# A change to a kernel

A Trainium2 kernel in raw Bass. Each change is traced through the code before it is run; then its result is given, and at the end why.

## The inputs

From the reference program:

~~~python
kernel_name = 'mk_decoder_postln_d1_seqx_r8_73bae4'
~~~

The reference program's inputs, by name, type and shape:

~~~text
x: float32 [8, 56, 128]
ctx_768: float32 [8, 1500, 96]
L0_attn_Wq: float32 [128, 128]
L0_attn_Wk: float32 [128, 128]
L0_attn_Wv: float32 [128, 128]
L0_attn_Wo: float32 [128, 128]
L0_attn_bo: float32 [128]
L0_attn_proj: float32 [16, 32, 8]
L0_xattn_Wq: float32 [128, 1024]
L0_xattn_Wk: float32 [96, 1024]
L0_xattn_Wv: float32 [96, 1024]
L0_xattn_Wo: float32 [1024, 128]
L0_xattn_bo: float32 [128]
L0_ffn_w_gate: int32 [384, 128]
L0_ffn_w_up: int32 [384, 128]
L0_ffn_w_down: int32 [128, 384]
~~~

## The kernel

This version passes the check below. Parts that the changes do not touch are left out, as marked.

~~~python
from contextlib import ExitStack
import concourse.bass as bass
from concourse import mybir
F32 = mybir.dt.float32
F32R = mybir.dt.float32r
I32 = mybir.dt.int32
ALU = mybir.AluOpType
ACT = mybir.ActivationFunctionType
AX = mybir.AxisListType
B, S, D = 8, 56, 128
SLOT = 64
PAIRS = B // 2
H = 16
DK = D // H
M = 32
G = 4
HG = H // G
KVW = HG * DK + HG
SELF_EPS = 1e-6
C, NCTX = 96, 1500
KT, KP = 12, 125
XD = 64
Q = H * S
QH = Q // 2
QT = Q // 128
KC = NCTX // 3
TU = 4
TW = NCTX // TU
HID = 384
HC = HID // 128
LN_EPS = 1e-5
SUM_P = 112
MAXES = [(j, c) for c in range(3) for j in range(QT)]
# ... lines 34 to 49 left out
PREP_SLOTS = 26
OUT_SLOTS = 6
def program(nc, x, ctx_in, sWq, sWk, sWv, sWo, sbo, proj, xWq, xWk, xWv, xWo, xbo, w_gate, w_up, w_down, out):
    with ExitStack() as stack:
        def sb(name, shape, dt=F32):
            return stack.enter_context(nc.sbuf_tensor(name, shape, dt))
        def ps(name, shape):
            return stack.enter_context(nc.psum_tensor(name, shape, F32))
        def sem(name):
            return stack.enter_context(nc.semaphore(name))
# ... lines 60 to 65 left out
        sbo_sb = sb("sbo_sb", [128, D])
# ... lines 67 to 69 left out
        ffn_int = sb("ffn_int", [128, 3, HC, 128], I32)
        ffn_nat = sb("ffn_nat", [128, 3, HC, 128])
        ffnT = sb("ffnT", [128, 3, HC, 128])
        x_sb = sb("x_sb", [128, PAIRS, D])
# ... lines 74 to 85 left out
        x1 = sb("x1", [128, PAIRS, D])
        x1b = sb("x1b", [128, PAIRS, D])
        x1T = sb("x1T", [128, 512])
# ... lines 89 to 109 left out
        def early(name, shape, dt=F32):
            return setup_only.enter_context(nc.sbuf_tensor(name, shape, dt))
# ... lines 112 to 117 left out
        phi = early("phi", [128, 2, PAIRS, H, M])
        kv = early("kv", [128, PAIRS, G, 2, KVW])
        phiqT = early("phiqT", [128, PAIRS, G, 128])
# ... lines 121 to 127 left out
        xT = early("xT", [128, 512])
# ... lines 129 to 150 left out
        PR = range(PAIRS)
        XW = [(n, j) for n in (0, 1) for j in PR]
        AB = [(i, par) for i in range(2) for par in range(2)]
        def xw(n, j):
            return ("xw", (n, j)), "dve"
        def wt(w, i):
            return ("wT", (w, i)), "act"
        def of_heads(name, i, par):
            return (name, (i, par)), "act"
        def act_(name, i):
            return (name, i), "act"
        def dve_(name, i):
            return (name, i), "dve"
        FILLS = ([("xT", "dve"), ("wT_kq", "dve"), ("kT", "dve"), ("projT", "act"), ("qT", "dve"), xw(0, 0),
# ... lines 165 to 175 left out
        FILL_AT = {name: i for i, (name, _) in enumerate(FILLS)}
        ACT_SETUP = (["projT", "square0", "square1", ("exp", (0, 0)), "wT_vo", "v0", "v", ("exp", (0, 1)),
# ... lines 178 to 186 left out
        def numerator_steps(j):
            return [("den0", j), ("den", j), ("rden", j), ("num0", j), ("num", j)]
        def residual_steps(j):
            return [("self", j), ("stats", j), ("aggr", j)]
        DVE_SETUP = (["xT", "wT_kq", "kT", "qT"]
                     + [s for i in range(2) for s in (("fmax", XW[i]), ("norm", i), ("shift", XW[i]), ("xw", XW[i]))]
                     + ["xbias"]
                     + [s for n in XW[2:4] for s in (("fmax", n), ("shift", n), ("xw", n))]
                     + [s for i in range(4) for s in (("eps", XW[i]), ("fmax", XW[4 + i]), ("shift", XW[4 + i]),
                                                      ("xw", XW[4 + i]))]
                     + [s for j in PR for s in (("kv", j), ("eps", (1, j)))]
                     + numerator_steps(0) + numerator_steps(1) + numerator_steps(2)
                     + residual_steps(0) + ["ve0"] + numerator_steps(3) + residual_steps(1)
                     + [("x1", 0)] + residual_steps(2) + [("x1T", 0)] + [("ffn", i) for i in range(3)]
                     + ["q0_hi1"] + residual_steps(3)
                     + ["ve"] + [("x1", j) for j in PR[1:]] + ["x1b"])
        POOL_SETUP = (["x_zero", "ident0", "ident", "wide_zero", "norm0", "norm1", "norm2", "mask0", "v_zero",
                       "minus_half"] + [("wide", hl) for hl in range(HG)] + [("mask", hl) for hl in range(HG)]
                      + [("ones", 0), ("ones", 1), "unorm_zero", "ones_nat0", "ones0", "rstd0", "rstd", "ones_nat1", "ones1"])
        setup = {"act": sem("act_setup"), "dve": sem("dve_setup"), "pool": sem("pool_setup"), "pe": sem("pe_setup")}
        ORDER = {"act": ACT_SETUP, "dve": DVE_SETUP, "pool": POOL_SETUP, "pe": [n for n, _ in FILLS]}
        COUNT = {e: {n: i + 1 for i, n in enumerate(names)} for e, names in ORDER.items()}
        said = {e: 0 for e in ORDER}
        def done(engine, ins, name):
            assert ORDER[engine][said[engine]] == name, (engine, name, ORDER[engine][said[engine]])
            said[engine] += 1
            ins.then_inc(setup[engine], 1)
        def after(eng, engine, name):
            eng.wait_ge(setup[engine], COUNT[engine][name])
        x_landed = sem("x_landed")
# ... lines 217 to 220 left out
        bias_landed = sem("bias_landed")
        xvo_landed = sem("xvo_landed")
        ffn_landed = sem("ffn_landed")
# ... lines 224 to 236 left out
        nat_ready = sem("nat_ready")
# ... lines 238 to 253 left out
        OUT_STEPS = ["y2", "stats", "aggr", "ve", "x2", "x2T", "silu", "hid", "y3", "stats3", "aggr3", "ve3", "x3"]
        def out_step(pair, name):
            return len(OUT_STEPS) * pair + OUT_STEPS.index(name) + 1
        def ring_base(b, par):
            pairs_out = 0 if isinstance(b, int) and b == 0 else None
            if pairs_out is None:
                if isinstance(b, int):
                    pairs_out = (b - 1) // 2
                    return PREP_SLOTS * (b + 1) + OUT_SLOTS * pairs_out
                k = b[1]
                return PREP_SLOTS * (2 * k + (1 if par else 2)) + PREP_SLOTS + OUT_SLOTS * k
            return PREP_SLOTS
        block = stack.enter_context(nc.Block())
        def slots(plan):
            n, number = 0, {}
            for at in sorted(plan):
                number[at] = n
                n += 2 if plan[at][0] == "down" else 1
            return number
        def sequence_loop(eng, work):
            work(0, 0, PREP_SLOTS, True, None, 1)
            with eng.Fori(0, 3) as k:
                per = 2 * PREP_SLOTS + OUT_SLOTS
                work(2 * k + 1, 1, per * k + 2 * PREP_SLOTS, True, None, k + 2)
                work(2 * k + 2, 0, per * k + 3 * PREP_SLOTS, True, k, k + 2)
            work(B - 1, 1, 3 * (2 * PREP_SLOTS + OUT_SLOTS) + 2 * PREP_SLOTS, False, None, None)
        LAST_BASE = 3 * (2 * PREP_SLOTS + OUT_SLOTS) + 2 * PREP_SLOTS
        FINAL = ["out", "x2T", "gate", "up", "down"]
        def wait(eng, s, value):
            if isinstance(value, int) and value <= 0:
                return
            eng.wait_ge(s, value)
# ... lines 286 to 288 left out
        def _(sp):
            after(sp, "pool", "x_zero")
            for par in range(2):
                sp.dma_start(x_sb[SLOT * par:SLOT * par + S, :, :],
                             x.rearrange("(j p) i d -> p i j d", p=2)[par]).then_inc(x_landed, 16)
            sp.dma_start(w_self[:, 2, :], sWv).then_inc(wvo_landed, 16)
            sp.dma_start(w_self[:, 3, :], sWo).then_inc(wvo_landed, 16)
            sp.dma_start(wv_nat[:], xWv).then_inc(xvo_landed, 16)
            sp.dma_start(wo_nat[:], xWo.rearrange("(n p) d -> p n d", p=128)).then_inc(xvo_landed, 16)
            for dst, bias in ((sbo_sb, sbo), (xbo_sb, xbo)):
                sp.dma_start(dst[:], bias.rearrange("(a d) -> a d", a=1).broadcast_to([128, D])).then_inc(bias_landed, 16)
            for b in range(2):
                sp.dma_start(ctx_nat[:, b], ctx_in[b].rearrange("(p t) c -> p t c", t=KT)).then_inc(ctx_landed[b], 16)
            sp.dma_start(ffn_int[:, 0], w_gate.rearrange("(c p) d -> p c d", p=128)).then_inc(ffn_landed, 16)
            sp.dma_start(ffn_int[:, 1], w_up.rearrange("(c p) d -> p c d", p=128)).then_inc(ffn_landed, 16)
            sp.dma_start(ffn_int[:, 2], w_down.rearrange("p (c h) -> p c h", c=HC)).then_inc(ffn_landed, 16)
            def place_maxima(par):
                sp.dma_start(q_hi[par][C:C + 1, :].rearrange("a (j q) -> a j q", j=QT).bitcast(F32),
                             max_row[:, :].bitcast(F32)).then_inc(maxrow_landed, 16)
            def work(b, par, load):
                if load:
                    wait(sp, cthi_ready, TU * (b + 1))
                    wait(sp, nat_ready, b + 1)
                    src = ctx_in[b + 2].rearrange("(p t) c -> p t c", t=KT)
                    sp.dma_start(ctx_nat[:, par], src).then_inc(ctx_landed[par], 16)
# ... lines 314 to 336 left out
        def _(pool):
# ... lines 338 to 371 left out
            done("pool", pool.memset(u_norm[:], 0.0), "unorm_zero")
            pool.memset(cn_hi[0][:, :, C:C + 1].bitcast(F32), 1.0)
            done("pool", pool.memset(cn_lo[0][:, :, C:C + 1].bitcast(F32), 0.0), "ones_nat0")
            after(pool, "pool", "ones_nat0")
            done("pool", pool.memset(ct_hi[0][C:C + 1, :].bitcast(F32), 1.0), "ones0")
            after(pool, "pool", "ones0")
            def split_queries(b, par):
                pool.wait_ge(qhi_ready, b + 1)
                if isinstance(b, int) and b == 0:
                    after(pool, "act", ("q0", 1))
                pool.sem_inc(pool_waited, 1)
                pool.tensor_tensor(q_lo[par][:], q_all[:, b, :], q_hi[par][0:C, :].bitcast(F32),
                                   ALU.subtract).then_inc(qlo_ready, 1)
            def split_context(b, par):
                pool.wait_ge(ctx_landed[par], 16 * landing(b, par))
                pool.wait_ge(nathi_ready, b + 1)
                pool.sem_inc(pool_waited, 1)
                pool.tensor_tensor(cn_lo[par][:, :, 0:C], ctx_nat[:, par], cn_hi[par][:, :, 0:C].bitcast(F32),
                                   ALU.subtract).then_inc(nat_ready, 1)
            def normalize(b, par):
                pool.wait_ge(rrow_landed, 16 * (b + 1))
                pool.sem_inc(pool_waited, 1)
                pool.partition_broadcast(rsum_all[:], rsum_row[0:1, :], C).then_inc(rall_ready, 1)
                pool.wait_ge(rall_ready, b + 1)
                pool.sem_inc(pool_waited, 1)
                pool.tensor_tensor(u_norm[:, :, par, 0:S], u[0:C, :].rearrange("c (h i) -> c h i", h=H),
                                   rsum_all[:].rearrange("c (h i) -> c h i", h=H), ALU.mult).then_inc(unorm_ready, 1)
            def rstd(pair, n, step):
                pool.wait_ge(out_steps, out_step(pair, step))
                pool.tensor_tensor(rstd2[:], ve2[:], minus_half[:, 0:1], ALU.pow).then_inc(rstd_ready, 1)
            def landing(b, par):
                if isinstance(b, int):
                    return b // 2 + 1
                return landing_of[0]
            landing_of = [None]
            split_context(0, 0)
            pool.wait_ge(nat_ready, 1)
            after(pool, "dve", "ve0")
            done("pool", pool.tensor_tensor(rstd1[:, 0:1], ve1[:, 0:1], minus_half[:, 0:1], ALU.pow), "rstd0")
            after(pool, "dve", "ve")
            done("pool", pool.tensor_tensor(rstd1[:, 1:], ve1[:, 1:], minus_half[:, 1:], ALU.pow), "rstd")
            after(pool, "pool", "rstd")
            split_queries(0, 0)
            pool.memset(cn_hi[1][:, :, C:C + 1].bitcast(F32), 1.0)
            done("pool", pool.memset(cn_lo[1][:, :, C:C + 1].bitcast(F32), 0.0), "ones_nat1")
            after(pool, "pool", "ones_nat1")
            pool.wait_ge(qlo_ready, 1)
            done("pool", pool.memset(ct_hi[1][C:C + 1, :].bitcast(F32), 1.0), "ones1")
            after(pool, "pool", "ones1")
# ... lines 421 to 436 left out
        def _(act):
# ... lines 438 to 441 left out
            act.dma_start(wk_nat[:], xWk).then_inc(xqk_landed, 16)
            def evacuate(dst, name, src, step=None, scale=1.0):
                after(act, "pe", name)
                done("act", act.activation(dst, src, ACT.Copy, scale=scale), step or name)
            def bank(name):
                return banks[FILL_AT[name] % len(banks)]
            evacuate(projT[:], "projT", bank("projT"))
# ... lines 449 to 451 left out
            def exp_features(n, j):
                after(act, "dve", ("xw", (n, j)))
                done("act", act.activation(phi[:, n, j], phi[:, n, j], ACT.Exp), ("exp", (n, j)))
# ... lines 455 to 461 left out
            def weight_copy(w, i):
                dst = {"q": wqT, "k": wkT, "v": wvT}[w]
                width = D if w == "q" else C
                src = bank(("wT", (w, i)))[:, 0:4 * width].rearrange("p (n c) -> p n c", n=4)
                evacuate(dst[:, 4 * i:4 * i + 4, :], ("wT", (w, i)), src)
            def qk_copy(i, par):
                dst = wqk[:, 8 * i:8 * i + 8, :].rearrange("p (n two) c -> p two n c", two=2)[:, par]
                src = bank(("wqk", (i, par)))[:, 0:4 * C].rearrange("p (n c) -> p n c", n=4)
                evacuate(dst, ("wqk", (i, par)), src, scale=float(XD) ** -0.5)
            def vo_copy(i, par):
                dst = wvo[:, 8 * i:8 * i + 8, :].rearrange("p (n two) d -> p two n d", two=2)[:, par]
                src = bank(("wvo", (i, par)))[0:C, :].rearrange("p (n d) -> p n d", n=4)
                evacuate(dst, ("wvo", (i, par)), src)
            def context_hi(b, par, slot, unit):
                act.wait_ge(mx_filled, slot + 1)
                act.activation(ct_hi[par][0:C, TW * unit:TW * unit + TW], mx[unit % 2][0:C, 0:TW],
                               ACT.Copy).then_inc(cthi_ready, 1)
            def context_rows_hi(b, par, landed):
                act.wait_ge(ctx_landed[par], 16 * landed)
                wait(act, pv_done, KT * (b - 1))
                act.activation(cn_hi[par][:, :, 0:C], ctx_nat[:, par], ACT.Copy).then_inc(nathi_ready, 1)
            def collect(b):
                act.wait_ge(pv_done, KT * (b + 1))
                wait(act, unorm_ready, b)
                for half in range(2):
                    act.activation(u[:, QH * half:QH * half + QH], acc[0:C + 1, half, 0:QH], ACT.Copy).then_inc(u_ready, 1)
            def tanh(pair, slot, at):
                act.wait_ge(mx_filled, slot + 1)
                act.activation(tanh_g[:], mx[at % 2][:, 0:HID], ACT.Tanh, scale=0.5).then_inc(tanh_ready, 1)
# ... lines 491 to 522 left out
            weight_copy("k", 1)
            weight_copy("v", 0)
            exp_features(1, 2)
            weight_copy("v", 1)
            qk_copy(1, 0)
            exp_features(1, 3)
            context_hi(0, 0, 0, 0)
            qk_copy(1, 1)
            for unit in range(1, TU):
                context_hi(0, 0, unit, unit)
            for j in PR:
                evacuate(phiqT[:, j], ("phiqT", j), bank(("phiqT", j)).rearrange("p (g s) -> p g s", g=G))
            context_rows_hi(0, 0, 1)
            def merged_copy(j):
                evacuate(mergedT[:, j], ("mergedT", j), bank(("mergedT", j))[:, 0:128])
            merged_copy(0)
            merged_copy(1)
            vo_copy(0, 0)
            merged_copy(2)
            vo_copy(0, 1)
            half = [bank(("q0", i))[0:C, :].rearrange("c (h s) -> c h s", s=SLOT)[:, :, 0:S] for i in range(2)]
            evacuate(q_hi[0][0:C, 0:QH].rearrange("c (h i) -> c h i", i=S), ("q0", 0), half[0], "q0_hi0")
            evacuate(q_all[:, 0, 0:QH].rearrange("c (h i) -> c h i", i=S), ("q0", 0), half[0])
            merged_copy(3)
            after(act, "dve", "q0_hi1")
            evacuate(q_all[:, 0, QH:].rearrange("c (h i) -> c h i", i=S), ("q0", 1), half[1])
            vo_copy(1, 0)
            vo_copy(1, 1)
            for i in range(3):
                src = bank(("ffnT", i))[:, 0:HID].rearrange("p (c n) -> p c n", c=HC)
                evacuate(ffnT[:, i], ("ffnT", i), src)
            for j in PR[1:]:
                evacuate(x1T[:, 128 * j:128 * j + 128], ("x1T", j), bank(("x1T", j))[:, 0:128])
# ... lines 556 to 565 left out
        def _(dve):
            def bank(name):
                return banks[FILL_AT[name] % len(banks)]
            after(dve, "pe", "xT")
# ... lines 570 to 573 left out
            for n, name in enumerate(("kT", "qT")):
                after(dve, "pe", name)
                done("dve", dve.tensor_scalar(kq_scaled[:, n], bank(name), float(DK) ** -0.5, None, ALU.mult), name)
            def context_lo(b, par, slot, unit):
                dve.wait_ge(mx_filled, slot + 1)
                dve.wait_ge(cthi_ready, TU * b + unit + 1)
                cols = slice(TW * unit, TW * unit + TW)
                dve.tensor_tensor(ct_lo[par][:, cols], mx[unit % 2][0:C, 0:TW], ct_hi[par][0:C, cols].bitcast(F32),
                                  ALU.subtract).then_inc(mx_freed, 1)
            def feature_max(n, j):
                name = ("xw", (n, j))
                after(dve, "pe", name)
                xw = bank(name).rearrange("p (h m) -> p h m", h=H)
                done("dve", dve.tensor_reduce(feat_max[:, n, j], xw, AX.X, ALU.max), ("fmax", (n, j)))
            def feature_shift(n, j):
                name = ("xw", (n, j))
                xw = bank(name).rearrange("p (h m) -> p h m", h=H)
                after(dve, "dve", ("fmax", (n, j)))
                done("dve", dve.tensor_tensor(feat_shift[:, n, j], half_sq[:, n, j], feat_max[:, n, j], ALU.add),
                     ("shift", (n, j)))
                after(dve, "dve", ("shift", (n, j)))
                done("dve", dve.tensor_tensor(phi[:, n, j], xw,
                                              feat_shift[:, n, j].unsqueeze(2).broadcast_to([128, H, M]),
                                              ALU.subtract), name)
            def add_eps(n, j):
                after(dve, "act", ("exp", (n, j)))
                done("dve", dve.tensor_scalar(phi[:, n, j], phi[:, n, j], SELF_EPS, None, ALU.add), ("eps", (n, j)))
            for n in range(2):
                feature_max(*XW[n])
                after(dve, "pe", ("norm", n))
                done("dve", dve.tensor_copy(half_sq[:, n], bank(("norm", n))[:, 0:PAIRS * H].rearrange(
                    "p (j h) -> p j h", j=PAIRS)), ("norm", n))
                after(dve, "dve", ("norm", n))
                feature_shift(*XW[n])
            dve.wait_ge(bias_landed, 32)
            dve.wait_ge(x_landed, 32)
            after(dve, "pe", "xT")
            done("dve", dve.tensor_tensor(x_sb[:], x_sb[:], sbo_sb[:].unsqueeze(1).broadcast_to([128, PAIRS, D]),
                                          ALU.add), "xbias")
            for n in XW[2:4]:
                feature_max(*n)
                feature_shift(*n)
            for i in range(4):
                add_eps(*XW[i])
                feature_max(*XW[4 + i])
                feature_shift(*XW[4 + i])
            after(dve, "pool", ("mask", HG - 1))
            for j in PR:
                context_lo(0, 0, j, j)
                after(dve, "pe", ("kv", j))
                src = bank(("kv", j))[:, 0:G * 2 * KVW].rearrange("p (n c) -> p n c", c=KVW)
                done("dve", dve.tensor_tensor(kv[:, j].rearrange("p g s c -> p (g s) c"), src,
                                              block_mask[:].unsqueeze(1).broadcast_to([128, G * 2, KVW]), ALU.mult),
                     ("kv", j))
                add_eps(1, j)
            def self_attention(j):
                after(dve, "pe", ("num", j))
                num = bank(("num", j))[:, 0:G * 2 * KVW].rearrange("p (g s c) -> p g s c", g=G, s=2)
                for par in range(2):
                    rows = slice(SLOT * par, SLOT * par + SLOT)
                    done("dve", dve.tensor_scalar(den[rows, j], num[rows, :, par, HG * DK:], float(M) * SELF_EPS, None,
                                                  ALU.add), ("den" if par else "den0", j))
                after(dve, "dve", ("den", j))
                done("dve", dve.reciprocal(rden[:, j], den[:, j]), ("rden", j))
                after(dve, "dve", ("rden", j))
                for par in range(2):
                    rows = slice(SLOT * par, SLOT * par + SLOT)
                    done("dve", dve.tensor_tensor(
                        merged[rows, j].rearrange("p (g h d) -> p g h d", g=G, h=HG),
                        num[rows, :, par, 0:HG * DK].rearrange("p g (h d) -> p g h d", h=HG),
                        rden[rows, j].unsqueeze(3).broadcast_to([SLOT, G, HG, DK]), ALU.mult),
                        ("num" if par else "num0", j))
            def residual(j):
                after(dve, "pe", ("self", j))
                done("dve", dve.tensor_tensor(y1[:, j], bank(("self", j))[:, 0:D], x_sb[:, j], ALU.add), ("self", j))
                after(dve, "dve", ("self", j))
                done("dve", dve.bn_stats(stats1[:, j], y1[:, j]), ("stats", j))
                after(dve, "dve", ("stats", j))
                done("dve", dve.bn_aggr(mv1[:, j], stats1[:, j]), ("aggr", j))
            def layer_norm(j):
                done("dve", dve.tensor_scalar(x1[:, j], y1[:, j], mv1[:, j, 0:1], rstd1[:, j:j + 1], ALU.subtract,
                                              ALU.mult), ("x1", j))
# ... lines 656 to 662 left out
            residual(1)
            after(dve, "pool", "rstd0")
            layer_norm(0)
            residual(2)
            after(dve, "pe", ("x1T", 0))
            done("dve", dve.tensor_copy(x1T[:, 0:128], bank(("x1T", 0))[:, 0:128]), ("x1T", 0))
            dve.wait_ge(ffn_landed, 48)
            for i in range(3):
                done("dve", dve.tensor_scalar(ffn_nat[:, i], ffn_int[:, i], 1.0 / 127.0, None, ALU.mult), ("ffn", i))
            after(dve, "pe", ("q0", 1))
            done("dve", dve.tensor_copy(q_hi[0][0:C, QH:].rearrange("c (h i) -> c h i", i=S),
                                        bank(("q0", 1))[0:C, :].rearrange("c (h s) -> c h s", s=SLOT)[:, :, 0:S]), "q0_hi1")
            after(dve, "dve", "q0_hi1")
            after(dve, "act", "q0_hi0")
            dve.sem_inc(qhi_ready, 1)
            residual(3)
            after(dve, "dve", ("aggr", PAIRS - 1))
            done("dve", dve.tensor_scalar(ve1[:, 1:], mv1[:, 1:, 1], LN_EPS, None, ALU.add), "ve")
            def chunk_max(slot, at, j, c):
                dve.wait_ge(mx_filled, slot + 1)
                dve.tensor_reduce(max_part[:, j, c:c + 1], mx[at % 2][:, 0:KC], AX.X, ALU.max).then_inc(mx_freed, 1)
            def join_maxima(b, slot):
                dve.wait_ge(mx_freed, slot)
                dve.tensor_reduce(max_neg[:], max_part[:], AX.X, ALU.max, negate=True).then_inc(maxneg_ready, 1)
            def copy_maxima(b, slot, at):
                dve.wait_ge(mx_filled, slot + 1)
                dve.tensor_copy(max_row[:], mx[at % 2][0:QT, 0:128]).then_inc(mx_freed, 1)
                dve.wait_ge(mx_freed, slot + 1)
                dve.sem_inc(maxrow_ready, 1)
            def exp_lo(g, t):
                dve.wait_ge(phi_ready, g + 1)
                wait(dve, pv_done, g - 2)
                dve.tensor_tensor(p_lo[t % 3][:], p_full[t % 2][:], p_hi[t % 3][:].bitcast(F32),
                                  ALU.subtract).then_inc(plo_ready, 1)
            def reciprocals(b):
                dve.wait_ge(sums_landed, 16 * (b + 1))
                dve.reciprocal(rsums[:], sums[:]).then_inc(rsums_ready, 1)
            def step(pair, ins, name):
                ins.then_inc(out_steps, 1)
                dve.wait_ge(out_steps, out_step(pair, name))
            def layer_norm_stats(pair, src, tail):
                dve.bn_stats(stats2[:], src).then_inc(out_steps, 1)
                dve.wait_ge(out_steps, out_step(pair, "stats" + tail))
                dve.sem_inc(dve_waited, 1)
                step(pair, dve.bn_aggr(mv2[:], stats2[:]), "aggr" + tail)
                step(pair, dve.tensor_scalar(ve2[:], mv2[:, 1:2], LN_EPS, None, ALU.add), "ve" + tail)
# ... lines 709 to 731 left out
            def finish_norm(pair, dst, n, name):
                dve.wait_ge(rstd_ready, 2 * pair + n)
                step(pair, dve.tensor_scalar(dst, y2[:], mv2[:, 0:1], rstd2[:], ALU.subtract, ALU.mult), name)
            def queries_hi(b, par):
                wait(dve, scores_ready, KT * (b - 1))
                dve.tensor_copy(q_hi[par][0:C, :], q_all[:, b, :]).then_inc(qhi_ready, 1)
# ... lines 738 to 784 left out
            for half in range(2):
                dve.wait_ge(recip_spread, half + 1)
                dve.tensor_tensor(u_norm[:, 8 * half:8 * half + 8, 1, 0:S],
                                  u[0:C, QH * half:QH * half + QH].rearrange("c (h i) -> c h i", i=S),
                                  acc[0:C, half, 0:QH].rearrange("c (h i) -> c h i", i=S), ALU.mult).then_inc(last_norm, 1)
            for n, what in enumerate(FINAL):
                output(what, PAIRS - 1, LAST_BASE + n, n)
# ... lines 792 to 795 left out
        def _(pe):
            def fill(name):
                n = FILL_AT[name]
                if n >= len(banks):
                    before, engine = FILLS[n - len(banks)]
                    after(pe, engine, before)
                return banks[n % len(banks)]
            def mm(dst, lhsT, rhs, start=True, stop=True):
                return pe.matmul(dst, lhsT, rhs, start=start, stop=stop, skip_group_check=True)
            after(pe, "pool", "ident")
            pe.wait_ge(x_landed, 32)
            dst = fill("xT")
            for j in PR:
                last = pe.transpose(dst[:, 128 * j:128 * j + 128], x_sb[:, j], ident[:])
            done("pe", last, "xT")
            def self_weights(name, first):
                dst = fill(name)
                for n in range(2):
                    last = pe.transpose(dst[:, 128 * n:128 * n + 128], w_self[:, first + n], ident[:])
                done("pe", last, name)
# ... lines 816 to 826 left out
            def random_features(n, j):
                after(pe, "act", "projT")
                after(pe, "dve", "qT" if n else "kT")
                done("pe", mm(fill(("xw", (n, j))), kq_scaled[:, n, 128 * j:128 * j + 128], projT[:]), ("xw", (n, j)))
            def weight_transposes(w, i):
                src = {"q": wq_nat, "k": wk_nat, "v": wv_nat}[w]
                width = D if w == "q" else C
                dst = fill(("wT", (w, i)))
                for n in range(4):
                    cols = slice(128 * (4 * i + n), 128 * (4 * i + n) + 128)
                    last = pe.transpose(dst[:, width * n:width * n + width], src[:, cols], ident[0:width, 0:width])
                done("pe", last, ("wT", (w, i)))
            def head_products(name, i, par, lhs, rhs, lhs_width, width):
                dst = fill((name, (i, par)))
                rows = slice(XD * par, XD * par + XD)
                for n in range(4):
                    last = mm(dst[0:lhs_width, width * n:width * n + width], lhs[rows, 4 * i + n, :],
                              rhs[rows, 4 * i + n, :])
                done("pe", last, (name, (i, par)))
            def half_norms(n):
                after(pe, "pool", "norm2")
                after(pe, "act", f"square{n}")
                dst = fill(("norm", n))
                for j in PR:
                    last = mm(dst[:, j * H:j * H + H], kq_sq[:, n, 128 * j:128 * j + 128], half_norm[:])
                done("pe", last, ("norm", n))
# ... lines 853 to 863 left out
            def ring(slot):
                wait(pe, mx_freed, slot - 1)
            def context_transposes(b, par, slot, unit, landed):
                ring(slot)
                pe.wait_ge(ctx_landed[par], 16 * landed)
                for n in range(KT // TU):
                    last = pe.transpose(mx[unit % 2][0:C, KP * n:KP * n + KP], ctx_nat[:, par, 3 * unit + n],
                                        ident[0:KP, 0:KP])
                last.then_inc(mx_filled, 1)
            def max_scores(b, par, slot, at, j, c):
                ring(slot)
                pe.wait_ge(qhi_ready, b + 1)
                pe.wait_ge(cthi_ready, TU * (b + 1))
                mm(mx[at % 2][:, 0:KC], q_hi[par][0:C, 128 * j:128 * j + 128],
                   ct_hi[par][0:C, KC * c:KC * c + KC]).then_inc(mx_filled, 1)
            def turn_maxima(b, slot, at):
                ring(slot)
                pe.wait_ge(maxneg_ready, b + 1)
                pe.transpose(mx[at % 2][0:QT, 0:128], max_neg[:], ident[:]).then_inc(mx_filled, 1)
            def scores(g, t, par, half):
                dst = sc[t % 2][0:KP, half, 0:QH]
                cols, keys = slice(QH * half, QH * half + QH), slice(t, NCTX, KT)
                keys = slice(KP * t, KP * t + KP)
                mm(dst, ct_hi[par][:, keys], q_hi[par][:, cols], True, False)
                mm(dst, ct_lo[par][:, keys], q_hi[par][0:C, cols], False, False)
                last = mm(dst, ct_hi[par][0:C, keys], q_lo[par][:, cols], False, True)
                if half:
                    last.then_inc(scores_ready, 1)
            def context_sum(t, par, half):
                dst = acc[0:C + 1, half, 0:QH]
                cols = slice(QH * half, QH * half + QH)
                mm(dst, cn_hi[par][:, t], p_hi[t % 3][:, cols], t == 0, False)
                mm(dst, cn_lo[par][:, t], p_hi[t % 3][:, cols], False, False)
                last = mm(dst, cn_hi[par][:, t], p_lo[t % 3][:, cols], False, t == KT - 1)
                if half:
                    last.then_inc(pv_done, 1)
# ... lines 900 to 921 left out
            def sum_step(b, t, par, part):
                if part == 0:
                    pe.wait_ge(plo_ready, KT * b + t + 1)
                    if t == 0:
                        pe.wait_ge(nat_ready, b + 1)
                if t == 0:
                    wait(pe, u_ready, 2 * b - 1 + part if not (isinstance(b, int) and b == 0) else 0)
                context_sum(t, par, part)
            def work(b, par, base, prep, pair, landed):
                plan = ring_plan(prep, pair is not None)
                number = slots(plan)
                def extra(t, p):
                    if (t, p) not in plan:
                        return
                    (kind, what), at = plan[(t, p)], number[(t, p)]
                    if kind == "transpose":
                        context_transposes(b + 1, 1 - par, base + at, what, landed)
                    elif kind == "max":
                        max_scores(b + 1, 1 - par, base + at, at, *what)
                    elif kind == "maxrow":
                        turn_maxima(b + 1, base + at, at)
                    else:
                        output(kind, pair, base + at, at)
                first = isinstance(b, int) and b == 0
                for t in range(KT):
# ... lines 947 to 963 left out
                    elif not first:
                        sum_step(b - 1, KT + t - 2, 1 - par, 1)
            def transposed_context(unit):
                context_transposes(0, 0, unit, unit, 1)
            def products_qk(i, par):
                head_products("wqk", i, par, wqT, wkT, D, C)
            def products_vo(i, par):
                head_products("wvo", i, par, wvT, wo_nat, C, D)
            def key_values(j):
                after(pe, "dve", ("eps", (0, j)))
                dst = fill(("kv", j))
                for g in range(G):
                    last = mm(dst[:, 2 * KVW * g:2 * KVW * (g + 1)].rearrange("p (s c) -> p s c", s=2),
                              phi[:, 0, j, HG * g:HG * g + HG, :].rearrange("p h m -> p (h m)"), v_masked[:, j, :, g, :])
                done("pe", last, ("kv", j))
            def turn_phiq(j):
                after(pe, "dve", ("eps", (1, j)))
                dst = fill(("phiqT", j))
                for g in range(G):
                    last = pe.transpose(dst[:, 128 * g:128 * g + 128],
                                        phi[:, 1, j, HG * g:HG * g + HG, :].rearrange("p h m -> p (h m)"), ident[:])
                done("pe", last, ("phiqT", j))
            def numerators(j):
                after(pe, "act", ("phiqT", j))
                after(pe, "dve", ("kv", j))
                dst = fill(("num", j))
                for g in range(G):
                    last = mm(dst[:, 2 * KVW * g:2 * KVW * (g + 1)], phiqT[:, j, g, :],
                              kv[:, j, g].rearrange("p s c -> p (s c)"))
                done("pe", last, ("num", j))
            def x1_transpose(j):
                after(pe, "dve", ("x1", j))
                done("pe", pe.transpose(fill(("x1T", j))[:, 0:128], x1[:, j], ident[:]), ("x1T", j))
            def turn_merged(j):
                after(pe, "dve", ("num", j))
                done("pe", pe.transpose(fill(("mergedT", j))[:, 0:128], merged[:, j], ident[:]), ("mergedT", j))
            def project(j):
                after(pe, "act", ("mergedT", j))
                done("pe", mm(fill(("self", j))[:, 0:D], mergedT[:, j], wT_self[:, 3]), ("self", j))
# ... lines 1003 to 1015 left out
            pe.wait_ge(xvo_landed, 32)
            weight_transposes("v", 0)
            random_features(1, 3)
            weight_transposes("v", 1)
            after(pe, "act", ("wT", ("k", 1)))
            products_qk(1, 0)
            transposed_context(0)
            after(pe, "act", "v")
            key_values(0)
            transposed_context(1)
            products_qk(1, 1)
            key_values(1)
            key_values(2)
            transposed_context(2)
            key_values(3)
            transposed_context(3)
            turn_phiq(0)
            turn_phiq(1)
            numerators(0)
            turn_phiq(2)
            numerators(1)
            turn_phiq(3)
# ... lines 1038 to 1042 left out
            after(pe, "act", ("wT", ("v", 1)))
            products_vo(0, 0)
            project(1)
            turn_merged(2)
            products_vo(0, 1)
            project(2)
            x1_transpose(0)
            after(pe, "dve", ("x1T", 0))
            after(pe, "act", ("wqk", AB[-1]))
            for i in range(2):
                dst = fill(("q0", i))
                for h in range(8):
                    last = mm(dst[0:C, SLOT * h:SLOT * h + SLOT], wqk[:, 8 * i + h], x1T[:, 0:SLOT])
                done("pe", last, ("q0", i))
            turn_merged(3)
            products_vo(1, 0)
            project(3)
            after(pe, "pool", "ones0")
            def first_maxima(n):
                max_scores(0, 0, TU + n, TU + n, *MAXES[n])
            first_maxima(0)
            products_vo(1, 1)
            for i in range(3):
                first_maxima(1 + i)
                after(pe, "dve", ("ffn", i))
                dst = fill(("ffnT", i))
                for c in range(HC):
                    last = pe.transpose(dst[:, 128 * c:128 * c + 128], ffn_nat[:, i, c], ident[:])
                done("pe", last, ("ffnT", i))
            for j in PR[1:]:
                x1_transpose(j)
# ... lines 1074 to 1076 left out
            def other_queries(h):
                dst = fill(("qk", h))[0:C, 0:(B - 1) * S].rearrange("c (b s) -> c b s", b=B - 1)
                done("pe", mm(dst, wqk[:, h], others), ("qk", h))
# ... lines 1080 to 1120 left out
_INS = ['x', 'ctx_768', 'L0_attn_Wq', 'L0_attn_Wk', 'L0_attn_Wv', 'L0_attn_Wo', 'L0_attn_bo', 'L0_attn_proj',
        'L0_xattn_Wq', 'L0_xattn_Wk', 'L0_xattn_Wv', 'L0_xattn_Wo', 'L0_xattn_bo',
        'L0_ffn_w_gate', 'L0_ffn_w_up', 'L0_ffn_w_down']
_OUTS = [((B, S, D), 'float32')]
def kernel(**inputs):
# ... lines 1126 to 1131 left out
    for name in _INS:
        a = _np.ascontiguousarray(inputs[name])
        arrays[f"in_{name}_dram"] = a
        args.append(nc.dram_tensor(f"in_{name}_dram", a.shape, _mybir.dt.from_np(a.dtype), kind="ExternalInput").ap())
    for i, (shape, dtype) in enumerate(_OUTS):
        dt = _mybir.dt.from_np(_np.dtype(dtype))
        args.append(nc.dram_tensor(f"out_{i}_dram", shape, dt, kind="ExternalOutput").ap())
# ... lines 1139 to 1143 left out
~~~

## The check

Each version is built for the chip and then run in the instruction-level simulator with its race detector on. The run must end, and the outputs must be finite and agree with the reference within bounds. A version can fail by a data race, a semaphore race, a deadlock, NaN or inf, wrong values, a read of memory that it has not written, or a refusal by the build. The simulator fills memory that was never written with NaN and refuses most reads of bytes that still belong to an earlier tile.

## Change 1, to the kernel above

~~~diff
--- before.py
+++ after.py
@@ -190,19 +190,18 @@
             return [("self", j), ("stats", j), ("aggr", j)]
         DVE_SETUP = (["xT", "wT_kq", "kT", "qT"]
                      + [s for i in range(2) for s in (("fmax", XW[i]), ("norm", i), ("shift", XW[i]), ("xw", XW[i]))]
-                     + ["xbias"]
-                     + [s for n in XW[2:4] for s in (("fmax", n), ("shift", n), ("xw", n))]
-                     + [s for i in range(4) for s in (("eps", XW[i]), ("fmax", XW[4 + i]), ("shift", XW[4 + i]),
-                                                      ("xw", XW[4 + i]))]
-                     + [s for j in PR for s in (("kv", j), ("eps", (1, j)))]
+                     + [s for n in XW[2:] for s in (("fmax", n), ("shift", n), ("xw", n))]
+                     + [("kv", j) for j in PR]
                      + numerator_steps(0) + numerator_steps(1) + numerator_steps(2)
                      + residual_steps(0) + ["ve0"] + numerator_steps(3) + residual_steps(1)
-                     + [("x1", 0)] + residual_steps(2) + [("x1T", 0)] + [("ffn", i) for i in range(3)]
+                     + [("x1", 0)] + residual_steps(2) + [("x1T", 0)]
                      + ["q0_hi1"] + residual_steps(3)
                      + ["ve"] + [("x1", j) for j in PR[1:]] + ["x1b"])
         POOL_SETUP = (["x_zero", "ident0", "ident", "wide_zero", "norm0", "norm1", "norm2", "mask0", "v_zero",
                        "minus_half"] + [("wide", hl) for hl in range(HG)] + [("mask", hl) for hl in range(HG)]
-                      + [("ones", 0), ("ones", 1), "unorm_zero", "ones_nat0", "ones0", "rstd0", "rstd", "ones_nat1", "ones1"])
+                      + [("ones", 0), ("ones", 1), "unorm_zero", "ones_nat0", "ones0"]
+                      + [("eps", j) for j in PR] + ["xbias"] + [("ffn", i) for i in range(3)]
+                      + ["rstd0", "rstd", "ones_nat1", "ones1"])
         setup = {"act": sem("act_setup"), "dve": sem("dve_setup"), "pool": sem("pool_setup"), "pe": sem("pe_setup")}
         ORDER = {"act": ACT_SETUP, "dve": DVE_SETUP, "pool": POOL_SETUP, "pe": [n for n, _ in FILLS]}
         COUNT = {e: {n: i + 1 for i, n in enumerate(names)} for e, names in ORDER.items()}
@@ -375,6 +374,17 @@
             after(pool, "pool", "ones_nat0")
             done("pool", pool.memset(ct_hi[0][C:C + 1, :].bitcast(F32), 1.0), "ones0")
             after(pool, "pool", "ones0")
+            for j in PR:
+                after(pool, "act", ("exp", (0, j)))
+                done("pool", pool.tensor_scalar(phi[:, 0, j], phi[:, 0, j], SELF_EPS, None, ALU.add), ("eps", j))
+            pool.wait_ge(bias_landed, 32)
+            pool.wait_ge(x_landed, 32)
+            after(pool, "pe", "xT")
+            done("pool", pool.tensor_tensor(x_sb[:], x_sb[:], sbo_sb[:].unsqueeze(1).broadcast_to([128, PAIRS, D]),
+                                            ALU.add), "xbias")
+            pool.wait_ge(ffn_landed, 48)
+            for i in range(3):
+                done("pool", pool.tensor_scalar(ffn_nat[:, i], ffn_int[:, i], 1.0 / 127.0, None, ALU.mult), ("ffn", i))
             def split_queries(b, par):
                 pool.wait_ge(qhi_ready, b + 1)
                 if isinstance(b, int) and b == 0:
@@ -526,13 +536,11 @@
             weight_copy("v", 1)
             qk_copy(1, 0)
             exp_features(1, 3)
-            context_hi(0, 0, 0, 0)
             qk_copy(1, 1)
-            for unit in range(1, TU):
-                context_hi(0, 0, unit, unit)
             for j in PR:
-                evacuate(phiqT[:, j], ("phiqT", j), bank(("phiqT", j)).rearrange("p (g s) -> p g s", g=G))
-            context_rows_hi(0, 0, 1)
+                after(act, "pe", ("phiqT", j))
+                done("act", act.activation(phiqT[:, j], bank(("phiqT", j)).rearrange("p (g s) -> p g s", g=G), ACT.Copy,
+                                           bias=SELF_EPS), ("phiqT", j))
             def merged_copy(j):
                 evacuate(mergedT[:, j], ("mergedT", j), bank(("mergedT", j))[:, 0:128])
             merged_copy(0)
@@ -540,12 +548,15 @@
             vo_copy(0, 0)
             merged_copy(2)
             vo_copy(0, 1)
+            for unit in range(TU):
+                context_hi(0, 0, unit, unit)
             half = [bank(("q0", i))[0:C, :].rearrange("c (h s) -> c h s", s=SLOT)[:, :, 0:S] for i in range(2)]
             evacuate(q_hi[0][0:C, 0:QH].rearrange("c (h i) -> c h i", i=S), ("q0", 0), half[0], "q0_hi0")
             evacuate(q_all[:, 0, 0:QH].rearrange("c (h i) -> c h i", i=S), ("q0", 0), half[0])
             merged_copy(3)
             after(act, "dve", "q0_hi1")
             evacuate(q_all[:, 0, QH:].rearrange("c (h i) -> c h i", i=S), ("q0", 1), half[1])
+            context_rows_hi(0, 0, 1)
             vo_copy(1, 0)
             vo_copy(1, 1)
             for i in range(3):
@@ -595,9 +606,6 @@
                 done("dve", dve.tensor_tensor(phi[:, n, j], xw,
                                               feat_shift[:, n, j].unsqueeze(2).broadcast_to([128, H, M]),
                                               ALU.subtract), name)
-            def add_eps(n, j):
-                after(dve, "act", ("exp", (n, j)))
-                done("dve", dve.tensor_scalar(phi[:, n, j], phi[:, n, j], SELF_EPS, None, ALU.add), ("eps", (n, j)))
             for n in range(2):
                 feature_max(*XW[n])
                 after(dve, "pe", ("norm", n))
@@ -605,27 +613,16 @@
                     "p (j h) -> p j h", j=PAIRS)), ("norm", n))
                 after(dve, "dve", ("norm", n))
                 feature_shift(*XW[n])
-            dve.wait_ge(bias_landed, 32)
-            dve.wait_ge(x_landed, 32)
-            after(dve, "pe", "xT")
-            done("dve", dve.tensor_tensor(x_sb[:], x_sb[:], sbo_sb[:].unsqueeze(1).broadcast_to([128, PAIRS, D]),
-                                          ALU.add), "xbias")
-            for n in XW[2:4]:
+            for n in XW[2:]:
                 feature_max(*n)
                 feature_shift(*n)
-            for i in range(4):
-                add_eps(*XW[i])
-                feature_max(*XW[4 + i])
-                feature_shift(*XW[4 + i])
             after(dve, "pool", ("mask", HG - 1))
             for j in PR:
-                context_lo(0, 0, j, j)
                 after(dve, "pe", ("kv", j))
                 src = bank(("kv", j))[:, 0:G * 2 * KVW].rearrange("p (n c) -> p n c", c=KVW)
                 done("dve", dve.tensor_tensor(kv[:, j].rearrange("p g s c -> p (g s) c"), src,
                                               block_mask[:].unsqueeze(1).broadcast_to([128, G * 2, KVW]), ALU.mult),
                      ("kv", j))
-                add_eps(1, j)
             def self_attention(j):
                 after(dve, "pe", ("num", j))
                 num = bank(("num", j))[:, 0:G * 2 * KVW].rearrange("p (g s c) -> p g s c", g=G, s=2)
@@ -645,6 +642,7 @@
                         ("num" if par else "num0", j))
             def residual(j):
                 after(dve, "pe", ("self", j))
+                after(dve, "pool", "xbias")
                 done("dve", dve.tensor_tensor(y1[:, j], bank(("self", j))[:, 0:D], x_sb[:, j], ALU.add), ("self", j))
                 after(dve, "dve", ("self", j))
                 done("dve", dve.bn_stats(stats1[:, j], y1[:, j]), ("stats", j))
@@ -666,9 +664,8 @@
             residual(2)
             after(dve, "pe", ("x1T", 0))
             done("dve", dve.tensor_copy(x1T[:, 0:128], bank(("x1T", 0))[:, 0:128]), ("x1T", 0))
-            dve.wait_ge(ffn_landed, 48)
-            for i in range(3):
-                done("dve", dve.tensor_scalar(ffn_nat[:, i], ffn_int[:, i], 1.0 / 127.0, None, ALU.mult), ("ffn", i))
+            for unit in range(TU):
+                context_lo(0, 0, unit, unit)
             after(dve, "pe", ("q0", 1))
             done("dve", dve.tensor_copy(q_hi[0][0:C, QH:].rearrange("c (h i) -> c h i", i=S),
                                         bank(("q0", 1))[0:C, :].rearrange("c (h s) -> c h s", s=SLOT)[:, :, 0:S]), "q0_hi1")
@@ -970,14 +967,14 @@
             def products_vo(i, par):
                 head_products("wvo", i, par, wvT, wo_nat, C, D)
             def key_values(j):
-                after(pe, "dve", ("eps", (0, j)))
+                after(pe, "pool", ("eps", j))
                 dst = fill(("kv", j))
                 for g in range(G):
                     last = mm(dst[:, 2 * KVW * g:2 * KVW * (g + 1)].rearrange("p (s c) -> p s c", s=2),
                               phi[:, 0, j, HG * g:HG * g + HG, :].rearrange("p h m -> p (h m)"), v_masked[:, j, :, g, :])
                 done("pe", last, ("kv", j))
             def turn_phiq(j):
-                after(pe, "dve", ("eps", (1, j)))
+                after(pe, "act", ("exp", (1, j)))
                 dst = fill(("phiqT", j))
                 for g in range(G):
                     last = pe.transpose(dst[:, 128 * g:128 * g + 128],
@@ -1019,16 +1016,12 @@
             weight_transposes("v", 1)
             after(pe, "act", ("wT", ("k", 1)))
             products_qk(1, 0)
-            transposed_context(0)
             after(pe, "act", "v")
             key_values(0)
-            transposed_context(1)
             products_qk(1, 1)
             key_values(1)
             key_values(2)
-            transposed_context(2)
             key_values(3)
-            transposed_context(3)
             turn_phiq(0)
             turn_phiq(1)
             numerators(0)
@@ -1047,6 +1040,8 @@
             products_vo(0, 1)
             project(2)
             x1_transpose(0)
+            for unit in range(2):
+                transposed_context(unit)
             after(pe, "dve", ("x1T", 0))
             after(pe, "act", ("wqk", AB[-1]))
             for i in range(2):
@@ -1054,6 +1049,8 @@
                 for h in range(8):
                     last = mm(dst[0:C, SLOT * h:SLOT * h + SLOT], wqk[:, 8 * i + h], x1T[:, 0:SLOT])
                 done("pe", last, ("q0", i))
+            for unit in range(2, TU):
+                transposed_context(unit)
             turn_merged(3)
             products_vo(1, 0)
             project(3)
@@ -1064,7 +1061,7 @@
             products_vo(1, 1)
             for i in range(3):
                 first_maxima(1 + i)
-                after(pe, "dve", ("ffn", i))
+                after(pe, "pool", ("ffn", i))
                 dst = fill(("ffnT", i))
                 for c in range(HC):
                     last = pe.transpose(dst[:, 128 * c:128 * c + 128], ffn_nat[:, i, c], ident[:])
~~~

### Trace

1. Hunks in the diff's order.
 - Order lists: `DVE_SETUP` loses "xbias", every "eps" and every "ffn". `POOL_SETUP` gains `("eps", j)`, "xbias" and `("ffn", i)` between "ones0" and "rstd0".
 - Pool: eleven new lines after "ones0" write `phi[:, 0, j]`, `x_sb` and `ffn_nat`.
 - ACT, first: `context_hi` calls and `context_rows_hi(0, 0, 1)` are removed. The `phiqT` copy becomes an activation with `bias=SELF_EPS`.
 - ACT, second: four `context_hi` calls come after `vo_copy(0, 1)`. `context_rows_hi(0, 0, 1)` comes after the `q_all` copy of `("q0", 1)`.
 - DVE: `add_eps`, "xbias" and "ffn" are removed, `residual` waits for pool "xbias", and `context_lo` for units 0 to 3 moves after `("x1T", 0)`.
 - PE: `key_values` waits on pool, `turn_phiq` on act. The context transposes move to either side of the q0 products, and the ffnT transposes wait on pool.

2. Does the Pool list match the code order? `done` asserts it. After "ones0" the code emits eps 0 to 3, xbias, ffn 0 to 2, then `split_context(0, 0)` (no `done`), "rstd0", "rstd", "ones_nat1", "ones1". The list has the same order.
 DVE: XW[2:] is six entries of fmax, shift, xw. The loop `for n in XW[2:]` emits exactly those, followed by kv 0 to 3. After `("x1T", 0)` the code emits "q0_hi1", as listed. Both orders agree.

3. Is `phi[:, 0, j]` ordered? ACT writes it with Exp and counts `("exp", (0, j))`. Pool waits for that and writes in place. PE waits for `("eps", j)` on pool before `key_values(j)`. Each handoff has a semaphore attached to the producing instruction.
 For n = 1 the epsilon is added after the transpose. PE waits for `("exp", (1, j))`, and ACT computes Copy(x) + SELF_EPS. Transposition moves values only, so adding the constant afterwards gives the same operand, padded rows included. The Trainium skill (ScalarE: Activation LUTs) gives the activation as func(scale * in + bias), so Copy with an immediate bias adds the constant.

4. `x_sb` on Pool: it waits for `bias_landed` 32, `x_landed` 32 and pe "xT", so the PE transposes have finished reading. DVE's `residual` waits for "xbias". All operands are in SBUF, so the rule that GpSimd cannot reach PSUM is kept. `ffn_nat` and `ffn_int` are SBUF too, `ffn_landed` 48 covers three DMAs, and PE waits for `("ffn", i)` on pool. These moves close.

5. Can the ring over the two `mx` banks still turn? `ring(slot)` waits for `mx_freed` >= slot - 1.
 - Slots 0 and 1: values -1 and 0, so no wait. They are issued after `x1_transpose(0)` and before q0.
 - Slot 2: needs 1 from `context_lo` of unit 0, issued by DVE after `("x1T", 0)` and before its q0 wait.
 - Slot 3: needs 2, from unit 1.
 - ACT issues `context_hi` for units 0 to 3 before the q0 evacuation, and PE issues units 2 and 3 after the q0 products, which need only `("x1T", 0)`, `wqk` and free banks.
 DVE units 2 and 3 wait for slots 2 and 3, which PE fills after q0 without waiting for `q0_hi1`. `first_maxima(0)` has slot 4 and needs 3. This part makes progress provided q0's banks are free; the line of `FILLS` that decides that is left out.

6. What else hung on `context_rows_hi(0, 0, 1)` at its old place? It is the first increment of `nathi_ready`: `act.activation(cn_hi[par][:, :, 0:C], ctx_nat[:, par], ACT.Copy).then_inc(nathi_ready, 1)`. Before the change it followed the `phiqT` copies, ahead of the merged copies and q0. Now it follows `after(act, "dve", "q0_hi1")` and the second `q_all` copy on ACT.
 The reader is Pool's `split_context(0, 0)`: `pool.wait_ge(nathi_ready, b + 1)`, which is 1 for b = 0. No hunk moves that call. Pool's order is still `split_context(0, 0)`, `pool.wait_ge(nat_ready, 1)`, `after(pool, "dve", "ve0")`, then "rstd0".

7. Does anything on the way to "q0_hi1" need "rstd0"? Going backwards from the ACT call:
 - ACT waits for dve "q0_hi1".
 - DVE waits for `after(dve, "pe", ("q0", 1))` before "q0_hi1".
 - PE waits for `after(pe, "dve", ("x1T", 0))` before the q0 products.
 - DVE copies x1T 0 after `after(dve, "pe", ("x1T", 0))`, and PE's `x1_transpose(0)` waits for dve `("x1", 0)`.
 - DVE issues `layer_norm(0)` after `after(dve, "pool", "rstd0")`.
 - Pool issues "rstd0" only once `nathi_ready` reaches 1 and `nat_ready` reaches 1.
 This returns to the ACT call. ACT stops even sooner, at the `("q0", 0)` evacuation, which depends on the same x1T.

8. Could another increment break the circle? `nathi_ready` is raised only in `context_rows_hi` among the printed lines. Later calls for b >= 1 lie in the steady loop, behind ACT's setup, so in-order ACT cannot reach them. The wait is for the value 1, which starts from 0. "rstd0" has one producer, checked by `done` against `POOL_SETUP`. In the old order ACT raised `nathi_ready` before q0, so Pool could reach "rstd0"; the move removes that.

9. State at the stop:
 - Pool is at `nathi_ready` >= 1, after ffn 2.
 - DVE is at the wait for pool "rstd0", after `residual(1)`.
 - PE is at `x1_transpose(0)`, waiting for dve `("x1", 0)`, or earlier at a bank.
 - ACT is at `context_hi(0, 0, 0, 0)`, where `mx_filled` is 0 because slot 0 is filled by `transposed_context(0)`, now issued after `x1_transpose(0)`.
 No count is open to timing, so every schedule stops here.

10. Weighing. The moved arithmetic, the handoffs of `phi`, `x_sb` and `ffn_nat`, and the ring show no race on the printed lines. The circle ACT `context_rows_hi`, Pool `split_context`, "rstd0", `("x1", 0)`, x1T, q0, "q0_hi1", ACT is met in setup, before any output. The forecast is a deadlock on every schedule.

Verdict before the run: it deadlocks (chance of passing: 3 in 100).

### Result

The version deadlocked.

~~~text
DeadlockException: Deadlock detected!
simulate(): machine quiescent with 13 timeline(s) still parked — deadlock:
  Core 0: ACT waits for PE, PE waits for DVE, DVE waits for PL, PL waits for ACT.
  The program has branches, so an instruction said to be still to come may never run.
  Core 0: ACT is stuck at I-401 (Activation, kernel.py:487): mx_filled (Sem120) is 0 and must be >= 1. PE I-1993 (Matmult, kernel.py:867) would add 1, but comes 4 instructions after I-1988, where PE is stuck; 113 more instructions would add to it.
  Core 0: PE is stuck at I-1988 (EventSemaphore, just before kernel.py:993): dve_setup (Sem101) is 61 and must be >= 62. DVE I-975 (TensorScalarPtr, kernel.py:652) w
~~~

## Trying a fix

Steps 6 to 9 hold: `mx_filled` 0 is ACT's wait, and `dve_setup` 61 of 62 is PE's for `("x1", 0)`; the message is cut at DVE. Pool must issue "rstd0" before `split_context(0, 0)`, which keeps `context_rows_hi` at its new place.

~~~diff
--- before.py
+++ after.py
@@ -415,8 +415,8 @@
                 return landing_of[0]
             landing_of = [None]
+            after(pool, "dve", "ve0")
+            done("pool", pool.tensor_tensor(rstd1[:, 0:1], ve1[:, 0:1], minus_half[:, 0:1], ALU.pow), "rstd0")
             split_context(0, 0)
             pool.wait_ge(nat_ready, 1)
-            after(pool, "dve", "ve0")
-            done("pool", pool.tensor_tensor(rstd1[:, 0:1], ve1[:, 0:1], minus_half[:, 0:1], ALU.pow), "rstd0")
             after(pool, "dve", "ve")
             done("pool", pool.tensor_tensor(rstd1[:, 1:], ve1[:, 1:], minus_half[:, 1:], ALU.pow), "rstd")
~~~

"rstd0" then needs only "ve0", so `("x1", 0)`, the transposes, q0 and "q0_hi1" can follow, and ACT reaches `context_rows_hi`. Pool's later "rstd" is not needed on that path. The order of `done` names and the `pool_waited` counts stay the same. The risk is a second fault behind the circle: a bank wait in the omitted `FILLS`, or a race among the moved Pool steps. Neither shows on the printed lines, so a pass is likely. Chance of passing: 82 in 100.

The patched version passed the check.

The pass confirms that issuing "rstd0" before `split_context(0, 0)` opens the circle, and that no second fault lay behind it in the check; the patched version was not run on a chip. It cures the fault and keeps ACT's new order. "rstd" stays behind the split, as it was before the patch. "Steps 6 to 9 hold" is too wide: step 7's "ACT stops even sooner, at the `("q0", 0)` evacuation" is false, as `context_hi` comes first.

## Why change 1 failed

A wait whose increment lies behind that same wait is never met. Before the change ACT called `context_rows_hi(0, 0, 1)` ahead of `merged_copy(0)` and all q0 work, which kept the Pool lines safe. A chip would hang too, since the Trainium skill (Debugging Trainium Hangs) names an unsatisfiable set of semaphore waits as a usual cause.

The trace in hindsight. The forecast was right. Steps 6 and 7 decided it, by asking who raises `nathi_ready` and following "rstd0" back to ACT. Step 7 is false in "ACT stops even sooner, at the `("q0", 0)` evacuation": the first `context_hi` precedes that evacuation, and ACT stops there, as step 9 says. Step 10 names the longer circle through "q0_hi1"; it is real, but the message prints the shorter one through `mx_filled`. Step 9's "or earlier at a bank" is settled: PE reached the wait for `("x1", 0)`. Step 5's free q0 banks rested on left-out `FILLS` lines; the patched version ran to the end, so they do come free. Step 8 partly rested on left-out loop lines.

To carry over. When a producer is moved later on one in-order engine, find every engine that waits for its increment and list what that engine issues after the wait. If the producer's new place depends on any of it, the waits form a circle.
